# A change to a kernel

A Trainium2 kernel in raw Bass. Each change is traced through the code before it is run; then its result is given, and at the end why.

## The inputs

From the reference program:

~~~python
kernel_name = 'mk_gnn_ffn_d1_gnn_r8_6e23d5'
~~~

The reference program's inputs, by name, type and shape:

~~~text
x: float32 [6250, 256]
src: int32 [100000]
dst: int32 [100000]
edge_attr_256: float32 [100000, 256]
L0_gnn_W1: float32 [512, 256]
L0_gnn_b1: float32 [256]
L0_gnn_W2: float32 [256, 256]
L0_gnn_b2: float32 [256]
L0_gnn_W3: float32 [256, 256]
L0_gnn_b3: float32 [256]
L0_ffn_W_fx: float32 [256, 512]
L0_ffn_b_fx: float32 [512]
L0_ffn_W_x: float32 [256, 512]
L0_ffn_b_x: float32 [512]
L0_ffn_W_slice: float32 [64, 64]
L0_ffn_b_slice: float32 [64]
L0_ffn_W_q: float32 [64, 64]
L0_ffn_W_k: float32 [64, 64]
L0_ffn_W_v: float32 [64, 64]
L0_ffn_W_out: float32 [512, 256]
L0_ffn_b_out: float32 [256]
L0_ffn_temperature: float32 [1, 8, 1, 1]
~~~

## The kernel

This version passes the check below. Parts that the changes do not touch are left out, as marked.

~~~python
from contextlib import ExitStack
import concourse.bass as bass
from concourse import mybir
F32 = mybir.dt.float32
BF16 = mybir.dt.bfloat16
I32 = mybir.dt.int32
ALU = mybir.AluOpType
ACT = mybir.ActivationFunctionType
AX = mybir.AxisListType
P = 128
UNROLL = 4
WINDOW = 64
ROWS_PER_PART = 2
GROUP = P * ROWS_PER_PART
CHUNK_GROUPS = 4
SPLIT = 2
WHOLE = CHUNK_GROUPS - SPLIT
EPS_LN = 1e-5
EPS_NORM = 1e-5
CREDIT = 16
def past(t, n):
    return not isinstance(t, int) or t >= n
def before(t, n):
    return not isinstance(t, int) or t < n
def run_steps(eng, step, total, peel_front, loop_trips):
    first = peel_front * UNROLL
    for t in range(first):
        step(t, t % UNROLL, t // UNROLL)
    with eng.Fori(peel_front, peel_front + loop_trips) as i:
        for s in range(UNROLL):
            step(i * UNROLL + s, s, i)
    for t in range((peel_front + loop_trips) * UNROLL, total):
        step(t, t % UNROLL, t // UNROLL)
def build(nc, x, dst, edges, w1, b1, w2, b2, w3, b3, w_fx, b_fx, w_x, b_x, w_slice, b_slice,
          w_q, w_k, w_v, w_out, b_out, temperature, out):
    N, F = x.shape
    E = edges.shape[0]
    KF = F // P
    H = temperature.shape[1]
    D, G = w_slice.shape
    S = H * G
    PAIRS = S // P
    TILES = -(-N // P)
    NPAD = TILES * P
    LAST_ROWS = N - (TILES - 1) * P
    GROUPS = -(-E // GROUP)
    LAST_EDGES = E - (GROUPS - 1) * GROUP
    LAST_PARTS = LAST_EDGES // ROWS_PER_PART
    CHUNKS = -(-GROUPS // CHUNK_GROUPS)
    CHUNK_EDGES = CHUNK_GROUPS * GROUP
    FULL_CHUNKS = E // CHUNK_EDGES
    TAIL_GROUPS = GROUPS - FULL_CHUNKS * CHUNK_GROUPS
    EDGE_TRIPS = FULL_CHUNKS // UNROLL
    GTILES = -(-GROUPS // P)
    FULL_GTILES = GROUPS // P
    WIDE = 488
    WIDES = -(-(N + WINDOW) // WIDE)
    AGG = WIDE * WIDES
    SCALE = float(D) ** -0.5
    assert F == KF * P and P == 2 * G and D == G and S == 512 and AGG >= N + WINDOW
    assert LAST_EDGES % ROWS_PER_PART == 0 and 2 * EDGE_TRIPS == TILES - 1
    MLP_CHUNKS = (TILES - 1) // 4
    with ExitStack() as ctx:
        def sb(name, shape, dt=F32):
            return ctx.enter_context(nc.sbuf_tensor(name, shape, dt))
        def sem(name):
            return ctx.enter_context(nc.semaphore(name))
        x_sb = sb("x_sb", [P, TILES, F])
# ... lines 69 to 78 left out
        def part(start, size):
            return ring_mem[:, start:start + size]
# ... lines 81 to 109 left out
        SPL = SPLIT * ROWS_PER_PART
        HOT = WHOLE * ROWS_PER_PART
# ... lines 112 to 122 left out
        xn = sb("xn", [P, UNROLL, F])
        xo = xn
        vw = xn[:, :, :]
        ln_t = sb("ln_t", [P, KF, 2 * P])
        w1a_sb = sb("w1a_sb", [P, KF, F])
# ... lines 128 to 150 left out
        bn6 = sb("bn6", [P, UNROLL, 6])
        mv1 = sb("mv1", [P, 2, 2])
        var_e = sb("var_e", [P, UNROLL])
        rstd1 = sb("rstd1", [P, 2])
# ... lines 155 to 168 left out
        ps = ctx.enter_context(nc.psum_tensor("ps", [P, 8, 512], F32))
# ... lines 170 to 192 left out
        bn_done = sem("bn_done")
# ... lines 194 to 196 left out
        xn1_ready = sem("xn1_ready")
        ln_tp = sem("ln_tp")
        ln_t_ready = sem("ln_t_ready")
        h1x_psum = sem("h1x_psum")
        h1x_ready = sem("h1x_ready")
# ... lines 202 to 248 left out
        def upper(v):
            return v.bitcast(BF16)[:, 1::2]
        def tiles_of(t0, n):
            return x_sb[:, bass.ds(t0, n), :]
        @block.sync
        def _(sp):
# ... lines 255 to 264 left out
            sp.dma_start(dst_i[whole:whole + 1, FULL_GTILES, LAST_EDGES:GROUP],
                         row[:, E - (GROUP - LAST_EDGES):E]).then_inc(dst_in, 16)
            def chunk(c, s, i):
                if past(c, UNROLL):
                    sp.wait_ge(sums_ready, c - UNROLL + 1)
                if before(c, FULL_CHUNKS):
                    sp.dma_start(ring[:, s].rearrange("p g k f -> p g (k f)"),
                                 edges[bass.ds(c * CHUNK_EDGES, CHUNK_EDGES), :].rearrange(
                                     "(g p k) f -> p g (k f)", p=P, k=ROWS_PER_PART)).then_inc(edge_in[s], 16)
                else:
                    e0 = FULL_CHUNKS * CHUNK_EDGES
                    e1 = (GROUPS - 1) * GROUP
                    sp.dma_start(ring[:, s, 0:TAIL_GROUPS - 1].rearrange("p g k f -> p g (k f)"),
                                 edges[e0:e1, :].rearrange("(g p k) f -> p g (k f)", p=P,
                                                           k=ROWS_PER_PART)).then_inc(edge_in[s], 16)
                    sp.dma_start(ring[0:LAST_PARTS, s, TAIL_GROUPS - 1].rearrange("p k f -> p (k f)"),
                                 edges[e1:E, :].rearrange("(p k) f -> p (k f)",
                                                          k=ROWS_PER_PART)).then_inc(edge_in[s], 16)
                if s == 0 and before(c, FULL_CHUNKS - 1):
                    if past(c, UNROLL):
                        sp.wait_ge(x_in, i * 16)
                    sp.dma_start(tiles_of(i * 2, 2),
                                 x[bass.ds(i * (2 * P), 2 * P), :].rearrange("(t p) f -> p t f", p=P)
                                 ).then_inc(x_in, 16)
            run_steps(sp, chunk, CHUNKS, 1, EDGE_TRIPS - 1)
            sp.wait_ge(x_clear, 1)
            sp.dma_start(x_sb[0:LAST_ROWS, TILES - 1, :], x[(TILES - 1) * P:N, :]).then_inc(x_tail_in, 16)
            sp.wait_ge(edges_done, 1)
            far = sp.value_load(far_i[0:1, 0:1], min_val=0, max_val=1)
            def reload(g, parts):
                sp.wait_ge(gen_group, g + 1)
                rows = bass.ds(g * GROUP, parts * ROWS_PER_PART)
                sp.dma_start(ring[0:parts, 0, 0].rearrange("p k f -> p (k f)"),
                             edges[rows, :].rearrange("(p k) f -> p (k f)", k=ROWS_PER_PART)).then_inc(gen_e_in, 16)
                sp.dma_start(g_dst[0:parts, :],
                             dst[rows].rearrange("(p k) -> p k", k=ROWS_PER_PART)).then_inc(gen_d_in, 16)
# ... lines 301 to 308 left out
            sp.dma_start(w3_sb, w3.rearrange("(k p) n -> p k n", p=P)).then_inc(w23_in, 16)
            sp.wait_ge(h1x_ready, 2 * (EDGE_TRIPS + 1))
            sp.dma_start(wx, w_x.rearrange("(k p) n -> p k n", p=P)).then_inc(fold_in, 16)
            sp.dma_start(bx_col, b_x.rearrange("(j p) -> p j", p=P), allow_slow_non_contiguous=True).then_inc(fold_in, 16)
# ... lines 313 to 328 left out
            def store(t, s, i):
                if s % 2 == 1:
                    sp.wait_ge(y_ready, t + 1)
                    sp.dma_start(out[bass.ds((t - 1) * P, 2 * P), :].rearrange("(t p) f -> p t f", p=P),
                                 o_sb[:, s - 1:s + 1, :]).then_inc(y_out[s // 2], 16)
                elif isinstance(t, int) and t == TILES - 1:
                    sp.wait_ge(y_ready, TILES)
                    sp.dma_start(out[t * P:N, :], o_sb[0:LAST_ROWS, s, :]).then_inc(y_out[0], 16)
            run_steps(sp, store, TILES, 0, MLP_CHUNKS)
            sp.wait_ge(y_out[0], 16 * (MLP_CHUNKS + 1))
            sp.wait_ge(y_out[1], 16 * MLP_CHUNKS)
        @block.gpsimd
        def _(pool):
# ... lines 342 to 351 left out
            pool.iota(row_no[:, :], [[0, 1]], base=0, channel_multiplier=1,
                      allow_small_or_imprecise_dtypes=True).then_inc(consts, 1)
            pool.memset(agg[:, 1, :], 0.0).then_inc(agg_clear, 1)
            pool.memset(x_sb[:, TILES - 1, :], 0.0).then_inc(x_clear, 1)
            pool.wait_ge(consts, 7)
            def rstd(mv, dest, n, ready, tiles_ready, step_sem, done, count):
                pool.wait_ge(ready, tiles_ready)
                pool.tensor_tensor(var_e[:, 0:n], mv, eps[:, 0:n], ALU.add).then_inc(step_sem, 1)
                pool.wait_ge(step_sem, count)
                pool.tensor_tensor(dest, var_e[:, 0:n], half[:, 0:n], ALU.pow).then_inc(done, 1)
            def ln_pair(i, n):
                rstd(mv1[:, 0:n, 1], rstd1[:, 0:n], n, mv1_ready, i * 2 + n, var1_ready, rstd1_ready, i + 1)
            def low_part(c, b, parts, rows):
                pool.wait_ge(rest_ready, c + 1)
                if past(c, 2):
                    pool.wait_ge(sums_ready, c - 1)
                v = rest[0:parts, b, 0:rows, :].rearrange("p k f -> p (k f)")
                pool.tensor_tensor(low[0:parts, b, 0:rows, :].rearrange("p k f -> p (k f)"), v, upper(v),
                                   ALU.subtract).then_inc(low_ready, 1)
            def chunk(c, s, i):
                if before(c, FULL_CHUNKS - 2):
                    low_part(c + 2, s % 2, P, SPL)
                elif c == FULL_CHUNKS - 2:
                    low_part(c + 2, s % 2, LAST_PARTS, (TAIL_GROUPS - WHOLE) * ROWS_PER_PART)
                if s == 0 and before(c, FULL_CHUNKS - 1):
                    ln_pair(i, 2)
            low_part(0, 0, P, SPL)
            low_part(1, 1, P, SPL)
            run_steps(pool, chunk, CHUNKS, 0, EDGE_TRIPS - 1)
            ln_pair(EDGE_TRIPS, 1)
            pool.wait_ge(h1x_ready, 2 * (EDGE_TRIPS + 1))
            pool.memset(blk_s, 0.0).then_inc(blk_clear, 1)
            pool.wait_ge(edges_done, 2)
            pool.wait_ge(b3_in, 16)
            def add_b3(i, n):
                pool.tensor_tensor(tiles_of(i * 4, n), tiles_of(i * 4, n),
                                   b3_bc.unsqueeze(1).broadcast_to([P, n, F]), ALU.add).then_inc(xb3_ready, 1)
            def rstd_chunk(i, n):
                rstd(mv4[:, 0:n, 1], rstd2[:, bass.ds(i * 4, n)], n, mv2_ready, i * 4 + n, var2_ready,
                     rstd2_ready, i + 1)
            add_b3(0, 4)
            add_b3(1, 4)
            rstd_chunk(0, 4)
            with pool.Fori(1, MLP_CHUNKS - 1) as i:
                add_b3(i + 1, 4)
                pool.wait_ge(rstd2_ready, i)
                rstd_chunk(i, 4)
            add_b3(MLP_CHUNKS, 1)
            pool.wait_ge(rstd2_ready, MLP_CHUNKS - 1)
# ... lines 401 to 405 left out
            def soft_step(t, s, i):
                if past(t, 1) and before(t, TILES + 1):
                    pool.wait_ge(sw_ready, t)
                    pool.wait_ge(sw_summed, t)
                    pool.tensor_tensor(sw_sum, sw_sum, soft[:, (s - 1) % UNROLL, :], ALU.add).then_inc(sw_summed, 1)
                if before(t, TILES):
                    pool.wait_ge(max_ready, t + 1)
                    v = soft[:, s, :].rearrange("p (h g) -> p h g", h=H)
                    pool.tensor_tensor(v, v, mx[:, s, :].unsqueeze(2).broadcast_to([P, H, G]),
                                       ALU.subtract).then_inc(shifted, 1)
            run_steps(pool, soft_step, TILES + 1, 1, (TILES - 1) // UNROLL - 1)
            pool.wait_ge(sw_tp, TILES)
            pool.wait_ge(sw_summed, TILES + 1)
            pool.memset(v_blk, 0.0).then_inc(att_clear, 1)
            pool.memset(a_blk, 0.0).then_inc(att_clear, 1)
            pool.wait_ge(late_in, 16 * 9)
            pool.wait_ge(att_t, 8)
            def residual(t, s, i):
                if past(t, UNROLL):
                    pool.wait_ge(y_ready, t - UNROLL + 1)
                pool.tensor_tensor(xo[:, s, :], x_sb[:, bass.ds(t, 1), :].rearrange("p a f -> p (a f)"),
                                   bout_bc, ALU.add).then_inc(xo_ready, 1)
            run_steps(pool, residual, TILES, 1, MLP_CHUNKS - 1)
        @block.scalar
        def _(act):
            act.dma_start(w1a_sb[:, :, :], w1[0:F, :].rearrange("(k p) n -> p k n", p=P)).then_inc(mlp_in, 16)
            act.dma_start(b1_sb[:, :], b1.rearrange("(m p) -> p m", p=P), allow_slow_non_contiguous=True).then_inc(mlp_in, 16)
            act.dma_start(b2_sb[:, :], b2.rearrange("(m p) -> p m", p=P), allow_slow_non_contiguous=True).then_inc(mlp_in, 16)
            act.wait_ge(mlp_in, 16 * 3)
            def ln_pair(i, n):
                act.wait_ge(ln_tp, i + 1)
                act.activation(ln_t[:, :, 0:n * P], ps[:, 4, :].rearrange("p (k c) -> p k c", k=KF)[:, :, 0:n * P],
                               ACT.Copy).then_inc(ln_t_ready, 1)
                act.wait_ge(h1x_psum, i + 1)
                for m in range(KF):
                    act.activation(h1x[:, m, bass.ds(i * 2 * P, n * P)], ps[:, 5, m * 256:m * 256 + n * P],
                                   ACT.Identity, bias=b1_sb[:, m:m + 1]).then_inc(h1x_ready, 1)
            with act.Fori(0, EDGE_TRIPS) as i:
                ln_pair(i, 2)
            ln_pair(EDGE_TRIPS, 1)
            def relus(i, cols):
                act.wait_ge(h1_sum, i + 1)
                act.activation(h1_t[:, :, 0:cols], h1_t[:, :, 0:cols], ACT.Relu).then_inc(h1_ready, 1)
                act.wait_ge(l2_psum, i + 1)
                for m in range(KF):
                    act.activation(h2_t[:, m, 0:cols], ps[:, 2 + m, 0:cols], ACT.Relu,
                                   bias=b2_sb[:, m:m + 1]).then_inc(h2_ready, 1)
            with act.Fori(0, MLP_CHUNKS) as i:
                relus(i, 4 * P)
            relus(MLP_CHUNKS, P)
            def copy_xn_t(t, b):
                act.wait_ge(tp_ready, t + 1)
                act.activation(xn_t[:, b], ps[:, 2 + b, 0:2 * P].rearrange("p (k n) -> p k n", k=KF),
                               ACT.Copy).then_inc(xn_t_ready, 1)
            def soft_step(t, s, i):
                if past(t, 3):
                    act.wait_ge(sw_tp, t - 2)
                    act.activation(sw_t[:, :, bass.ds((t - 3) * P, P)],
                                   ps[:, 6 + (s - 3) % 2, :].rearrange("p (j n) -> p j n", j=PAIRS),
                                   ACT.Copy).then_inc(sw_t_ready, 1)
                if before(t, TILES - 1):
                    if past(t, 1):
                        act.wait_ge(logits_ready, t)
                    copy_xn_t(t + 1, (s + 1) % 2)
                if before(t, TILES):
                    act.wait_ge(shifted, t + 1)
                    act.activation(soft[:, s, :], soft[:, s, :], ACT.Exp).then_inc(exp_ready, 1)
            copy_xn_t(0, 0)
            run_steps(act, soft_step, TILES + 3, 2, (TILES - 1) // UNROLL - 2)
            act.wait_ge(att_clear, 1)
            act.wait_ge(att_t, 4)
# ... lines 477 to 479 left out
            def stage_step(t, s, i):
                if past(t, UNROLL):
                    act.wait_ge(y_psum, t - UNROLL + 1)
                act.activation(stage[:, s, :].rearrange("p (j n) -> p j n", j=PAIRS),
                               sw_t[:, :, bass.ds(t * P, P)], ACT.Copy).then_inc(staged, 1)
            act.wait_ge(att_t, 8)
            run_steps(act, stage_step, TILES, 1, MLP_CHUNKS - 1)
        @block.vector
        def _(dve):
            done = [0]
            def then(ins):
                ins.then_inc(prep_v, 1)
                done[0] += 1
                return done[0]
# ... lines 494 to 498 left out
            for t in range(GTILES):
                n = then(dve.tensor_scalar(rel_g[:, t, :], dst_f[:, t, :], base_col[:, t:t + 1], None, ALU.subtract))
            dve.wait_ge(prep_v, n)
            dve.wait_ge(prep_v, then(dve.tensor_reduce(far_col[:, :], rel_g, AX.X, ALU.max)))
            then(dve.tensor_reduce(far_one[:, :], far_col[:, :], AX.X, ALU.max))
            dve.wait_ge(prep_t, 1)
            for k in range(ROWS_PER_PART):
                for t in range(GTILES):
                    n = min(P, CHUNKS * CHUNK_GROUPS - t * P)
                    then(dve.tensor_copy(rel[:, t * P:t * P + n, k], ps[:, 6 + k, t * P:t * P + n]))
            dve.wait_ge(prep_t, 2)
            then(dve.tensor_copy(base_i[0:1, :], ps[0:1, 5, :]))
            dve.wait_ge(prep_v, then(dve.tensor_reduce(far_col[0:1, 0:1], ps[0:1, 4, 0:P], AX.X, ALU.max)))
            table = then(dve.tensor_scalar(far_i[0:1, 0:1], far_col[0:1, 0:1], float(WINDOW), None, ALU.is_ge))
            dve.wait_ge(prep_v, table)
            dve.wait_ge(agg_clear, 2)
            dve.wait_ge(consts, 7)
            dve.tensor_scalar(row_ok[:, :], row_no[:, :], float(LAST_ROWS), None, ALU.is_lt).then_inc(groups_added, CREDIT)
            base_regs = [dve.alloc_register(f"base{n}") for n in range(UNROLL * CHUNK_GROUPS)]
            base_of = [None] * len(base_regs)
            def one_hot(dest, c, first, n, done):
                where = rel[:, bass.ds(c * CHUNK_GROUPS + first, n), :].rearrange("p g k -> p (g k)")
                shape = [P, n * ROWS_PER_PART, WINDOW]
                dve.tensor_tensor(dest, iota_w[:, :].unsqueeze(1).broadcast_to(shape),
                                  where.unsqueeze(2).broadcast_to(shape), ALU.is_equal).then_inc(done, 1)
            def hot_whole(c, b):
                one_hot(hot_f[:, b], c, 0, WHOLE, hot_ready)
            def hot_parts(c, b):
                one_hot(hot_b[:, b], c, WHOLE, SPLIT, hot_ready)
            def c_buf(s):
                return s % 2
            def split_rest(c, s, i, parts, rows, loads):
                dve.wait_ge(edge_in[s], i * 16 + loads * 16)
                v = ring[0:parts, s, WHOLE:, :, :].rearrange("p g k f -> p (g k f)")[:, 0:rows * F]
                dve.tensor_tensor(rest[0:parts, c_buf(s), 0:rows, :].rearrange("p k f -> p (k f)"), v, upper(v),
                                  ALU.subtract).then_inc(rest_ready, 1)
            def norm_stats(i, n):
                for a in range(n):
                    dve.bn_stats(bn6[:, a, :], x_sb[:, bass.ds(i * 2 + a, 1), :].rearrange("p a f -> p (a f)")
                                 ).then_inc(bn_done, 1)
                dve.wait_ge(bn_done, i * 2 + n)
                dve.tensor_copy(carrier[:, :], bn6[:, 0, 0:1])
                for a in range(n):
                    dve.bn_aggr(mv1[:, a, :], bn6[:, a, :]).then_inc(mv1_ready, 1)
            def norm_rows(i, n):
                dve.wait_ge(rstd1_ready, i + 1)
                for a in range(n):
                    dve.tensor_scalar(xn[:, a, :], x_sb[:, bass.ds(i * 2 + a, 1), :].rearrange("p a f -> p (a f)"),
                                      mv1[:, a, 0:1], rstd1[:, a:a + 1], ALU.subtract, ALU.mult).then_inc(xn1_ready, 1)
            def chunk(c, s, i):
                if s == 0:
                    dve.load(base_regs, base_i[0:1, bass.ds(i * (UNROLL * CHUNK_GROUPS), UNROLL * CHUNK_GROUPS)])
                    for n, r in enumerate(base_regs):
                        base_of[n] = dve.snap(r, min_val=0, max_val=N)
                dve.wait_ge(sums_ready, c + 1)
                ahead = []
                if before(c, FULL_CHUNKS - 2):
                    trip = i if s < 2 else i + 1
                    ahead.append(lambda: split_rest(c + 2, (s + 2) % UNROLL, trip, P, SPL, 1))
                elif c == FULL_CHUNKS - 2:
                    ahead.append(lambda: split_rest(c + 2, (s + 2) % UNROLL, (c + 2) // UNROLL, LAST_PARTS,
                                                    (TAIL_GROUPS - WHOLE) * ROWS_PER_PART, 2))
                if before(c, CHUNKS - 2):
                    ahead.append(lambda: hot_whole(c + 2, s % 2))
                    ahead.append(lambda: hot_parts(c + 2, s % 2))
                for g in range(CHUNK_GROUPS if before(c, FULL_CHUNKS) else TAIL_GROUPS):
                    dve.wait_ge(groups_added, c * CHUNK_GROUPS + (CREDIT + g))
                    win = agg[:, :, bass.ds(base_of[s * CHUNK_GROUPS + g], WINDOW)]
                    dve.tensor_tensor(win, win, ps[:, s, g * P:(g + 1) * P].rearrange("p (h n) -> p h n", h=KF),
                                      ALU.add).then_inc(groups_added, 1)
                    if ahead:
                        ahead.pop(0)()
                if before(c, FULL_CHUNKS - 1):
                    if s == 0:
                        dve.wait_ge(x_in, i * 16 + 16)
                        norm_stats(i, 2)
                    if s == 1:
                        norm_rows(i, 2)
            for c in range(2):
                hot_whole(c, c)
                split_rest(c, c, 0, P, SPL, 1)
                hot_parts(c, c)
            run_steps(dve, chunk, CHUNKS, 0, EDGE_TRIPS - 1)
            dve.wait_ge(x_tail_in, 16)
            norm_stats(EDGE_TRIPS, 1)
            norm_rows(EDGE_TRIPS, 1)
            dve.wait_ge(groups_added, CREDIT + GROUPS)
            dve.drain().then_inc(edges_done, 1)
            far = dve.value_load(far_i[0:1, 0:1], min_val=0, max_val=1)
            with dve.If(far > 0):
                for n in range(512 // WINDOW):
                    dve.tensor_scalar(g_iota[:, n * WINDOW:(n + 1) * WINDOW], iota_w[:, :], float(n * WINDOW), None,
                                      ALU.add).then_inc(gen_v, 1)
                dve.wait_ge(gen_v, 8)
                dve.drain().then_inc(gen_group, 1)
                PER_GROUP = 3 + WIDES
                def far_group(g, parts):
                    step = g * PER_GROUP + 8
                    dve.wait_ge(gen_d_in, g * 16 + 16)
                    dve.tensor_copy(g_abs[0:parts, :], g_dst[0:parts, :]).then_inc(gen_v, 1)
                    dve.tensor_scalar(g_cov[0:parts, :], rel[0:parts, bass.ds(g, 1), :].rearrange("p g k -> p (g k)"),
                                      float(WINDOW), float(4 * AGG), ALU.is_lt, ALU.mult).then_inc(gen_v, 1)
                    dve.wait_ge(gen_v, step + 2)
                    dve.tensor_tensor(g_abs[0:parts, :], g_abs[0:parts, :], g_cov[0:parts, :], ALU.add).then_inc(gen_v, 1)
                    for w in range(WIDES):
                        dve.wait_ge(gen_v, step + (3 + w))
                        dve.tensor_scalar(g_win[0:parts, :], g_abs[0:parts, :], float(w * WIDE), None,
                                          ALU.subtract).then_inc(gen_v, 1)
                        dve.wait_ge(gen_v, step + (4 + w))
                        for k in range(ROWS_PER_PART):
                            dve.tensor_scalar(g_hot[0:parts, k, :], g_iota[0:parts, :], g_win[0:parts, k:k + 1], None,
                                              ALU.is_equal).then_inc(gen_hot, 1)
                        dve.wait_ge(gen_sums, g * WIDES + (w + 1))
                        view = agg[:, :, w * WIDE:(w + 1) * WIDE]
                        last = dve.tensor_tensor(view, view, ps[:, 0:2, 0:WIDE], ALU.add)
                        last.then_inc(groups_added, 1)
                        dve.wait_ge(groups_added, g * WIDES + (CREDIT + GROUPS + w + 1))
                    dve.memset(g_cov, 0.0).then_inc(gen_group, 1)
# ... lines 617 to 620 left out
            def add_h1(i, cols):
                dve.wait_ge(l1_psum, i + 1)
                dve.tensor_tensor(h1_t[:, :, 0:cols], ps[:, 0:2, 0:cols], h1x[:, :, bass.ds(i * 4 * P, cols)],
                                  ALU.add).then_inc(h1_sum, 1)
            def residual(i, n):
                if past(i, 1):
                    dve.wait_ge(var2_ready, i)
                dve.wait_ge(xb3_ready, i + 1)
# ... lines 629 to 634 left out
                for a in range(n):
                    dve.bn_stats(bn6[:, a, :], x_sb[:, bass.ds(i * 4 + a, 1), :].rearrange("p a f -> p (a f)")
                                 ).then_inc(bn2_done, 1)
                dve.wait_ge(bn2_done, i * 4 + n)
                dve.tensor_copy(carrier[:, :], bn6[:, 0, 0:1])
                for a in range(n):
                    dve.bn_aggr(mv4[:, a, :], bn6[:, a, :]).then_inc(mv2_ready, 1)
                dve.wait_ge(mv2_ready, i * 4 + n)
                dve.tensor_copy(mean2[:, bass.ds(i * 4, n)], mv4[:, 0:n, 0]).then_inc(mean2_ready, 1)
            def heads(v):
                return v.rearrange("p (h g) -> p h g", h=H)
            folded = [0]
            def fold_step(ins):
                ins.then_inc(fold_v, 1)
                folded[0] += 1
                return folded[0]
            dve.wait_ge(h1x_ready, 2 * (EDGE_TRIPS + 1))
            add_h1(0, 4 * P)
            dve.wait_ge(fold_in, 16 * 6)
# ... lines 654 to 666 left out
            for k in range(KF):
                fold_step(dve.tensor_tensor(heads(wc[:, k, :]), heads(ps[:, 6 + k, :]), inv_all, ALU.mult))
            add_h1(MLP_CHUNKS, P)
            residual(MLP_CHUNKS - 1, 4)
            dve.wait_ge(fold_t, 3)
            dve.wait_ge(fold_v, fold_step(dve.tensor_tensor(heads(c_bc), heads(ps[:, 6, :]),
                                                            bsl_bc.unsqueeze(1).broadcast_to([P, H, G]), ALU.add)))
            dve.wait_ge(fold_v, fold_step(dve.tensor_tensor(heads(c_bc), heads(c_bc), inv_all, ALU.mult)))
            residual(MLP_CHUNKS, 1)
            dve.wait_ge(rstd2_ready, MLP_CHUNKS + 1)
            def normalise(t, s):
                if past(t, UNROLL):
                    dve.wait_ge(xn_used, t - UNROLL + 1)
                dve.tensor_scalar(xn[:, s, :], x_sb[:, bass.ds(t, 1), :].rearrange("p a f -> p (a f)"),
                                  mean2[:, bass.ds(t, 1)], rstd2[:, bass.ds(t, 1)], ALU.subtract, ALU.mult
                                  ).then_inc(xn2_ready, 1)
            def soft_step(t, s, i):
                if before(t, TILES - 1):
                    normalise(t + 1, (s + 1) % UNROLL)
                if past(t, 1):
                    r = (s - 1) % UNROLL
                    dve.wait_ge(exp_ready, t)
# ... lines 689 to 691 left out
                    dve.wait_ge(recip_ready, t)
                    if isinstance(t, int) and t == TILES:
                        dve.tensor_scalar(rc[:, r, :], rc[:, r, :], row_ok[:, 0:1], None, ALU.mult).then_inc(recip_ready, 1)
                        dve.wait_ge(recip_ready, t + 1)
                    dve.tensor_tensor(heads(soft[:, r, :]), heads(soft[:, r, :]),
                                      rc[:, r, :].unsqueeze(2).broadcast_to([P, H, G]), ALU.mult).then_inc(sw_ready, 1)
                if before(t, TILES):
                    dve.wait_ge(logits_ready, t + 1)
                    if past(t, UNROLL):
                        dve.wait_ge(sw_tp, t - UNROLL + 1)
                        dve.wait_ge(sw_summed, t - UNROLL + 2)
# ... lines 703 to 706 left out
            normalise(0, 0)
            run_steps(dve, soft_step, TILES + 1, 1, (TILES - 1) // UNROLL - 1)
            n_att = [0]
            def att_step(ins):
                ins.then_inc(att_v, 1)
                n_att[0] += 1
                return n_att[0]
# ... lines 714 to 719 left out
            att_step(dve.tensor_scalar(rnorm, norm, EPS_NORM, None, ALU.add))
            n = att_step(dve.tensor_tensor(nb, bfx_bc, norm.unsqueeze(2).broadcast_to([P, PAIRS, D]), ALU.mult))
            dve.wait_ge(att_v, n)
            n = att_step(dve.reciprocal(rnorm, rnorm))
# ... lines 724 to 728 left out
            dve.wait_ge(att_v, n)
            att_step(dve.tensor_tensor(tok, tok, rnorm.unsqueeze(2).broadcast_to([P, PAIRS, D]), ALU.mult))
            dve.wait_ge(att_t, 3)
            att_step(dve.tensor_copy(tok_t[0:D, :], ps[0:D, 2, :]))
# ... lines 733 to 743 left out
            dve.wait_ge(biased, TILES + 1)
            att_step(dve.tensor_tensor(at3, sp3, att_mx[0:G, :].unsqueeze(2).broadcast_to([G, H, G]), ALU.subtract))
            dve.wait_ge(att_t, 6)
            att_step(dve.tensor_copy(vw, ps[:, 4:6, :].rearrange("p b (j f) -> p (b j) f", f=F)))
# ... lines 748 to 751 left out
            dve.wait_ge(att_v, n)
            att_step(dve.tensor_tensor(at3, at3, att_rc[0:G, :].unsqueeze(2).broadcast_to([G, H, G]), ALU.mult))
            dve.wait_ge(att_t, 7)
            ap = ps[:, 6, 0:PAIRS * G].rearrange("p (j g) -> p j g", j=PAIRS)
# ... lines 756 to 760 left out
            def finish(t, s, i):
                dve.wait_ge(y_psum, t + 1)
                dve.wait_ge(xo_ready, t + 1)
                if past(t, UNROLL):
                    dve.wait_ge(y_out[s // 2], i * 16)
                dve.tensor_tensor(o_sb[:, s, :], ps[:, s, 0:F], xo[:, s, :], ALU.add).then_inc(y_ready, 1)
            run_steps(dve, finish, TILES, 1, MLP_CHUNKS - 1)
        @block.tensor
        def _(pe):
            mm = nc.tensor.matmul
            tr = nc.tensor.transpose
            pe.wait_ge(consts, 7)
# ... lines 773 to 784 left out
            def chunk(c, s, i):
                pe.wait_ge(hot_ready, c * 2 + 2)
                if before(c, FULL_CHUNKS):
                    pe.wait_ge(edge_in[s], i * 16 + 16)
                else:
                    pe.wait_ge(edge_in[s], i * 16 + 32)
                pe.wait_ge(groups_added, c * CHUNK_GROUPS + (CREDIT - (UNROLL - 1) * CHUNK_GROUPS))
                groups = CHUNK_GROUPS if before(c, FULL_CHUNKS) else TAIL_GROUPS
                for g in range(groups):
                    parts = P if before(c, FULL_CHUNKS) or g < groups - 1 else LAST_PARTS
                    if g == WHOLE:
                        pe.wait_ge(low_ready, c + 1)
                    for h in range(KF):
                        cols = slice(h * P, (h + 1) * P)
                        terms = []
                        if g < WHOLE:
                            for k in range(ROWS_PER_PART):
                                terms.append((ring[0:parts, s, g, k, cols],
                                              hot_f[0:parts, s % 2, g * ROWS_PER_PART + k, :]))
                        else:
                            for k in range(ROWS_PER_PART):
                                n = (g - WHOLE) * ROWS_PER_PART + k
                                for v in (upper(ring[0:parts, s, g, k, cols]), upper(rest[0:parts, s % 2, n, cols]),
                                          low[0:parts, s % 2, n, cols]):
                                    terms.append((v, hot_b[0:parts, s % 2, n, :]))
                        for n, (v, hot) in enumerate(terms):
                            last = mm(ps[:, s, g * P + h * WINDOW:g * P + (h + 1) * WINDOW], lhsT=v, rhs=hot,
                                      start=(n == 0), stop=(n == len(terms) - 1))
                last.then_inc(sums_ready, 1)
                if before(c, FULL_CHUNKS - 1):
                    if s == 2:
                        ln_transposes(i, 2)
                    if s == 3:
                        first_layer_x(i, 2)
            def ln_transposes(i, n):
                pe.wait_ge(xn1_ready, i * 2 + n)
                for a in range(n):
                    for k in range(KF):
                        last = tr(ps[:, 4, k * 256 + a * P:k * 256 + (a + 1) * P], xn[:, a, k * P:(k + 1) * P],
                                  ident[:, :])
                last.then_inc(ln_tp, 1)
            def first_layer_x(i, n):
                pe.wait_ge(ln_t_ready, i + 1)
                for m in range(KF):
                    for k in range(KF):
                        last = mm(ps[:, 5, m * 256:m * 256 + n * P], lhsT=w1a_sb[:, k, m * P:(m + 1) * P],
                                  rhs=ln_t[:, k, 0:n * P], start=(k == 0), stop=(k == KF - 1))
                last.then_inc(h1x_psum, 1)
            run_steps(pe, chunk, CHUNKS, 0, EDGE_TRIPS)
            ln_transposes(EDGE_TRIPS, 1)
            first_layer_x(EDGE_TRIPS, 1)
            pe.wait_ge(edges_done, 1)
            far = pe.value_load(far_i[0:1, 0:1], min_val=0, max_val=1)
            def far_group(g, parts):
                pe.wait_ge(gen_e_in, g * 16 + 16)
                for w in range(WIDES):
                    pe.wait_ge(gen_hot, g * (2 * WIDES) + (2 * w + 2))
                    for h in range(KF):
                        for k in range(ROWS_PER_PART):
                            last = mm(ps[:, h, 0:WIDE], lhsT=ring[0:parts, 0, 0, k, h * P:(h + 1) * P],
                                      rhs=g_hot[0:parts, k, 0:WIDE], start=(k == 0), stop=(k == ROWS_PER_PART - 1))
                    last.then_inc(gen_sums, 1)
            with pe.If(far > 0):
                with pe.Fori(0, GROUPS - 1) as g:
                    far_group(g, P)
                far_group(GROUPS - 1, LAST_PARTS)
            pe.wait_ge(edges_done, 2)
            def layer1(i, cols):
                for m in range(KF):
                    for k in range(KF):
                        last = mm(ps[:, m, 0:cols], lhsT=w1b_sb[:, k, m * P:(m + 1) * P],
                                  rhs=agg[:, k, bass.ds(i * 4 * P, cols)], start=(k == 0), stop=(k == KF - 1))
                last.then_inc(l1_psum, 1)
            def layer2(i, cols):
                pe.wait_ge(h1_ready, i + 1)
                for m in range(KF):
                    for k in range(KF):
                        last = mm(ps[:, 2 + m, 0:cols], lhsT=w2_sb[:, k, m * P:(m + 1) * P],
                                  rhs=h1_t[:, k, 0:cols], start=(k == 0), stop=(k == KF - 1))
                last.then_inc(l2_psum, 1)
            def layer3(i, n):
                pe.wait_ge(h2_ready, i * 2 + 2)
                if past(i, 1):
                    pe.wait_ge(x2_ready, i)
                for a in range(n):
                    for k in range(KF):
                        last = mm(ps[:, 4 + a // 2, (a % 2) * F:(a % 2 + 1) * F],
                                  lhsT=h2_t[:, k, a * P:(a + 1) * P], rhs=w3_sb[:, k, :],
                                  start=(k == 0), stop=(k == KF - 1))
                last.then_inc(l3_psum, 1)
# ... lines 875 to 890 left out
            for j in range(PAIRS):
                for k in range(KF):
                    last = mm(ps[:, 6 + k, j * P:(j + 1) * P], lhsT=wx_t[:, k, j, :], rhs=blk_s, start=True, stop=True)
            last.then_inc(fold_t, 1)
            layer2(MLP_CHUNKS - 1, 4 * P)
            layer1(MLP_CHUNKS, P)
            pe.wait_ge(fold_v, 7)
            for j in range(PAIRS):
                last = mm(ps[:, 6, j * P:(j + 1) * P], lhsT=bx_rep[:, j, :], rhs=blk_s, start=True, stop=True)
            last.then_inc(fold_t, 1)
            layer3(MLP_CHUNKS - 1, 4)
            layer2(MLP_CHUNKS, P)
            layer3(MLP_CHUNKS, 1)
            def tp_rows(t, s):
                pe.wait_ge(xn2_ready, t + 1)
                for k in range(KF):
                    last = tr(ps[:, 2 + s % 2, k * P:(k + 1) * P], xn[:, s, k * P:(k + 1) * P], ident[:, :])
                last.then_inc(tp_ready, 1)
            def soft_step(t, s, i):
                r = (s - 3) % UNROLL
                if past(t, 3):
                    pe.wait_ge(sw_ready, t - 2)
                    for k in range(KF):
                        last = mm(ps[:, 4 + k, :], lhsT=xn[:, r, k * P:(k + 1) * P], rhs=soft[:, r, :],
                                  start=isinstance(t, int) and t == 3, stop=isinstance(t, int) and t == TILES + 2)
                    last.then_inc(xn_used, 1)
                if before(t, TILES):
                    pe.wait_ge(xn_t_ready, t + 1)
                    if past(t, 2):
                        pe.wait_ge(biased, t - 1)
                    for k in range(KF):
                        last = mm(ps[:, s % 2, :], lhsT=xn_t[:, s % 2, k, :], rhs=wc[:, k, :],
                                  start=(k == 0), stop=(k == KF - 1))
                    last.then_inc(logits_ready, 1)
                if past(t, 3):
                    if past(t, 5):
                        pe.wait_ge(sw_t_ready, t - 4)
                    for j in range(PAIRS):
                        last = tr(ps[:, 6 + (s - 3) % 2, j * P:(j + 1) * P], soft[:, r, j * P:(j + 1) * P], ident[:, :])
                    last.then_inc(sw_tp, 1)
                if before(t, TILES - 1):
                    tp_rows(t + 1, (s + 1) % UNROLL)
            pe.wait_ge(fold_v, 9)
            tp_rows(0, 0)
            run_steps(pe, soft_step, TILES + 3, 2, (TILES - 1) // UNROLL - 2)
            pe.wait_ge(sw_summed, TILES + 1)
            for j in range(PAIRS):
                last = mm(ps[:, 0, j:j + 1], lhsT=sw_sum[:, j * P:(j + 1) * P], rhs=ones[:, 0:1], start=True, stop=True)
            last.then_inc(att_t, 1)
            pe.wait_ge(att_v, 1)
            pe.wait_ge(late_in, 16 * 9)
            for j in range(PAIRS):
                for k in range(KF):
                    last = mm(ps[:, 1, j * P:(j + 1) * P], lhsT=s_t[:, k, j * P:(j + 1) * P],
                              rhs=wfx_sb[:, k, j * P:(j + 1) * P], start=(k == 0), stop=(k == KF - 1))
            last.then_inc(att_t, 1)
# ... lines 947 to 950 left out
            pe.wait_ge(att_v, 9)
            mm(ps[0:D, 0, :], lhsT=wq_sb[0:D, :], rhs=tok_t[0:D, :], start=True, stop=True)
            mm(ps[0:D, 1, :], lhsT=wk_sb[0:D, :], rhs=tok_t[0:D, :], start=True, stop=True)
            mm(ps[:, 3, :], lhsT=wv2_sb[0:D, :], rhs=tok_t[0:D, :], start=True, stop=True).then_inc(att_t, 1)
            pe.wait_ge(att_a, 1)
            pe.wait_ge(att_v, 10)
            for h in range(H):
                last = mm(ps[0:G, 2, h * G:(h + 1) * G], lhsT=q_t[0:D, h * G:(h + 1) * G],
                          rhs=k_t[0:D, h * G:(h + 1) * G], start=True, stop=True)
            last.then_inc(att_t, 1)
# ... lines 961 to 975 left out
            def project(t, s, i):
                pe.wait_ge(staged, t + 1)
                if past(t, UNROLL):
                    pe.wait_ge(y_ready, t - UNROLL + 1)
                for j in range(PAIRS):
                    last = mm(ps[:, s, 0:F], lhsT=stage[:, s, j * P:(j + 1) * P], rhs=m_blk[:, j, :],
                              start=(j == 0), stop=(j == PAIRS - 1))
                last.then_inc(y_psum, 1)
            run_steps(pe, project, TILES, 1, MLP_CHUNKS - 1)
_INS = ['x', 'dst', 'edge_attr_256', 'L0_gnn_W1', 'L0_gnn_b1', 'L0_gnn_W2', 'L0_gnn_b2', 'L0_gnn_W3', 'L0_gnn_b3',
        'L0_ffn_W_fx', 'L0_ffn_b_fx', 'L0_ffn_W_x', 'L0_ffn_b_x', 'L0_ffn_W_slice', 'L0_ffn_b_slice',
        'L0_ffn_W_q', 'L0_ffn_W_k', 'L0_ffn_W_v', 'L0_ffn_W_out', 'L0_ffn_b_out', 'L0_ffn_temperature']
def kernel(**inputs):
    import numpy as np
    import concourse.bacc as bacc
    from concourse.bass_utils import run_bass_kernel_spmd as run
    nc = bacc.Bacc("TRN2", target_bir_lowering=False, num_devices=1)
    arrays = {f"{n}_in": np.ascontiguousarray(inputs[n]) for n in _INS}
    args = [nc.dram_tensor(n, a.shape, mybir.dt.from_np(a.dtype), kind="ExternalInput").ap()
            for n, a in arrays.items()]
    out = nc.dram_tensor("result", inputs['x'].shape, F32, kind="ExternalOutput").ap()
    build(nc, *args, out)
    return run(nc, [arrays], core_ids=[0]).results[0]["result"]
~~~

## The check

Each version is built for the chip and then run in the instruction-level simulator with its race detector on. The run must end, and the outputs must be finite and agree with the reference within bounds. A version can fail by a data race, a semaphore race, a deadlock, NaN or inf, wrong values, a read of memory that it has not written, or a refusal by the build. The simulator fills memory that was never written with NaN and refuses most reads of bytes that still belong to an earlier tile. The race detector takes semaphore waits and drains, with what follows from them, as order. Queue order serves between TensorE's matmuls and transposes, except in the row-tile case below; on another engine it does not order a compute instruction's write after an earlier compute instruction's read, whatever the distance. It also counts as data races, when nothing orders them, two engines on one PSUM bank and 32-partition quadrant, reads included; two matmuls from different row tiles of one tiling mode into one bank and quadrant; and two Pool instructions in which different Q7 cores both read or both write the same 16 partitions, the cores being counted from each operand's start partition. A wait on an engine's compute instruction covers its earlier compute instructions. Most reads of SBUF or PSUM bytes last written under another tensor's name are refused, padding included.

## Change 1, to the kernel above

~~~diff
--- before.py
+++ after.py
@@ -373,7 +373,7 @@
                     low_part(c + 2, s % 2, P, SPL)
                 elif c == FULL_CHUNKS - 2:
                     low_part(c + 2, s % 2, LAST_PARTS, (TAIL_GROUPS - WHOLE) * ROWS_PER_PART)
-                if s == 0 and before(c, FULL_CHUNKS - 1):
+                if s == 1 and before(c, FULL_CHUNKS - 1):
                     ln_pair(i, 2)
             low_part(0, 0, P, SPL)
             low_part(1, 1, P, SPL)
@@ -436,8 +436,8 @@
                 act.wait_ge(ln_tp, i + 1)
                 act.activation(ln_t[:, :, 0:n * P], ps[:, 4, :].rearrange("p (k c) -> p k c", k=KF)[:, :, 0:n * P],
                                ACT.Copy).then_inc(ln_t_ready, 1)
-                act.wait_ge(h1x_psum, i + 1)
                 for m in range(KF):
+                    act.wait_ge(h1x_psum, i * 2 + (m + 1))
                     act.activation(h1x[:, m, bass.ds(i * 2 * P, n * P)], ps[:, 5, m * 256:m * 256 + n * P],
                                    ACT.Identity, bias=b1_sb[:, m:m + 1]).then_inc(h1x_ready, 1)
             with act.Fori(0, EDGE_TRIPS) as i:
@@ -532,19 +532,18 @@
                 v = ring[0:parts, s, WHOLE:, :, :].rearrange("p g k f -> p (g k f)")[:, 0:rows * F]
                 dve.tensor_tensor(rest[0:parts, c_buf(s), 0:rows, :].rearrange("p k f -> p (k f)"), v, upper(v),
                                   ALU.subtract).then_inc(rest_ready, 1)
-            def norm_stats(i, n):
-                for a in range(n):
-                    dve.bn_stats(bn6[:, a, :], x_sb[:, bass.ds(i * 2 + a, 1), :].rearrange("p a f -> p (a f)")
-                                 ).then_inc(bn_done, 1)
+            def norm_stats(i, a):
+                dve.bn_stats(bn6[:, a, :], x_sb[:, bass.ds(i * 2 + a, 1), :].rearrange("p a f -> p (a f)")
+                             ).then_inc(bn_done, 1)
+            def norm_sums(i, n):
                 dve.wait_ge(bn_done, i * 2 + n)
                 dve.tensor_copy(carrier[:, :], bn6[:, 0, 0:1])
                 for a in range(n):
                     dve.bn_aggr(mv1[:, a, :], bn6[:, a, :]).then_inc(mv1_ready, 1)
-            def norm_rows(i, n):
+            def norm_rows(i, a):
                 dve.wait_ge(rstd1_ready, i + 1)
-                for a in range(n):
-                    dve.tensor_scalar(xn[:, a, :], x_sb[:, bass.ds(i * 2 + a, 1), :].rearrange("p a f -> p (a f)"),
-                                      mv1[:, a, 0:1], rstd1[:, a:a + 1], ALU.subtract, ALU.mult).then_inc(xn1_ready, 1)
+                dve.tensor_scalar(xn[:, a, :], x_sb[:, bass.ds(i * 2 + a, 1), :].rearrange("p a f -> p (a f)"),
+                                  mv1[:, a, 0:1], rstd1[:, a:a + 1], ALU.subtract, ALU.mult).then_inc(xn1_ready, 1)
             def chunk(c, s, i):
                 if s == 0:
                     dve.load(base_regs, base_i[0:1, bass.ds(i * (UNROLL * CHUNK_GROUPS), UNROLL * CHUNK_GROUPS)])
@@ -571,17 +570,21 @@
                 if before(c, FULL_CHUNKS - 1):
                     if s == 0:
                         dve.wait_ge(x_in, i * 16 + 16)
-                        norm_stats(i, 2)
+                    if s < 2:
+                        norm_stats(i, s)
                     if s == 1:
-                        norm_rows(i, 2)
+                        norm_sums(i, 2)
+                    if s >= 2:
+                        norm_rows(i, s - 2)
             for c in range(2):
                 hot_whole(c, c)
                 split_rest(c, c, 0, P, SPL, 1)
                 hot_parts(c, c)
             run_steps(dve, chunk, CHUNKS, 0, EDGE_TRIPS - 1)
             dve.wait_ge(x_tail_in, 16)
-            norm_stats(EDGE_TRIPS, 1)
-            norm_rows(EDGE_TRIPS, 1)
+            norm_stats(EDGE_TRIPS, 0)
+            norm_sums(EDGE_TRIPS, 1)
+            norm_rows(EDGE_TRIPS, 0)
             dve.wait_ge(groups_added, CREDIT + GROUPS)
             dve.drain().then_inc(edges_done, 1)
             far = dve.value_load(far_i[0:1, 0:1], min_val=0, max_val=1)
@@ -811,11 +814,11 @@
                             last = mm(ps[:, s, g * P + h * WINDOW:g * P + (h + 1) * WINDOW], lhsT=v, rhs=hot,
                                       start=(n == 0), stop=(n == len(terms) - 1))
                 last.then_inc(sums_ready, 1)
-                if before(c, FULL_CHUNKS - 1):
-                    if s == 2:
-                        ln_transposes(i, 2)
-                    if s == 3:
-                        first_layer_x(i, 2)
+                if past(c, UNROLL):
+                    if s == 0:
+                        ln_transposes(i - 1, 2)
+                    if s == 1 or s == 2:
+                        first_layer_x(i - 1, 2, s - 1)
             def ln_transposes(i, n):
                 pe.wait_ge(xn1_ready, i * 2 + n)
                 for a in range(n):
@@ -823,16 +826,20 @@
                         last = tr(ps[:, 4, k * 256 + a * P:k * 256 + (a + 1) * P], xn[:, a, k * P:(k + 1) * P],
                                   ident[:, :])
                 last.then_inc(ln_tp, 1)
-            def first_layer_x(i, n):
-                pe.wait_ge(ln_t_ready, i + 1)
-                for m in range(KF):
-                    for k in range(KF):
-                        last = mm(ps[:, 5, m * 256:m * 256 + n * P], lhsT=w1a_sb[:, k, m * P:(m + 1) * P],
-                                  rhs=ln_t[:, k, 0:n * P], start=(k == 0), stop=(k == KF - 1))
+            def first_layer_x(i, n, m):
+                if m == 0:
+                    pe.wait_ge(ln_t_ready, i + 1)
+                else:
+                    pe.wait_ge(h1x_ready, i * 2 + 1)
+                for k in range(KF):
+                    last = mm(ps[:, 5, m * 256:m * 256 + n * P], lhsT=w1a_sb[:, k, m * P:(m + 1) * P],
+                              rhs=ln_t[:, k, 0:n * P], start=(k == 0), stop=(k == KF - 1))
                 last.then_inc(h1x_psum, 1)
-            run_steps(pe, chunk, CHUNKS, 0, EDGE_TRIPS)
+            run_steps(pe, chunk, CHUNKS, 1, EDGE_TRIPS - 1)
+            first_layer_x(EDGE_TRIPS - 1, 2, 1)
             ln_transposes(EDGE_TRIPS, 1)
-            first_layer_x(EDGE_TRIPS, 1)
+            for m in range(KF):
+                first_layer_x(EDGE_TRIPS, 1, m)
             pe.wait_ge(edges_done, 1)
             far = pe.value_load(far_i[0:1, 0:1], min_val=0, max_val=1)
             def far_group(g, parts):
~~~

### Trace

1. Hunks in order.
 - Pool `chunk`: `ln_pair(i, 2)` moves from `s == 0` to `s == 1` (mv1_ready, var1_ready, rstd1_ready; var_e, rstd1).
 - Scalar `ln_pair`: the h1x_psum wait goes inside the m loop with value `i * 2 + (m + 1)` (bank 5, h1x).
 - Vector: `norm_stats` is split into `norm_stats(i, a)` and `norm_sums(i, n)`, and `norm_rows` takes one `a` (bn6, bn_done, carrier, mv1, xn, xn1_ready).
 - Vector `chunk` and tail: stats at s 0 and 1, sums at s 1, rows at s 2 and 3.
 - Tensor `chunk`: transposes of pair i-1 at s 0, its first layer by halves at s 1 and 2, under `past(c, UNROLL)` (banks 4, 5).
 - `first_layer_x(i, n, m)`: one half per call, h1x_psum +1 per half, new wait on h1x_ready. One trip is peeled, and the tail calls are added.

2. Sizes. Write ET for EDGE_TRIPS. The printed sizes give FULL_CHUNKS = 100000 // 1024 = 97 and ET = 97 // 4 = 24, so 4*ET-1 < FULL_CHUNKS-1. Since ET = FULL_CHUNKS // 4, FULL_CHUNKS is at least 4*ET+1. A value of 4*ET+2 would run the s 0 pair one time too many. So FULL_CHUNKS = 4*ET+1. The `c == FULL_CHUNKS - 2` branch prepares chunk FULL_CHUNKS as the tail chunk, so CHUNKS = 4*ET+2: the last two chunks are 4*ET (s 0, full) and 4*ET+1 (s 1, tail).

3. Does each pair occur once on every engine?
 - Vector: `run_steps(dve, chunk, CHUNKS, 0, EDGE_TRIPS - 1)` loops over i = 0..ET-2, then plain c = 4*ET-4..4*ET+1. `before(c, 4*ET)` admits s 0..3 of trip ET-1 and excludes both last chunks. Pairs 0..ET-1, then the single.
 - Pool: s 1 at c = 4*ET-3 is admitted, 4*ET+1 is not. Pairs 0..ET-1, then `ln_pair(EDGE_TRIPS, 1)`.
 - Tensor: peeled c 0..3 do nothing. The loop i = 1..ET-1 transposes pairs 0..ET-2. c = 4*ET transposes pair ET-1, c = 4*ET+1 does its m 0, and the call after the steps does m 1. Then come the single's transpose and two halves. All counts agree.

4. Semaphore values. h1x_psum reaches 2i+1 and 2i+2 for pair i; Scalar waits for exactly those, 1 and 2 first, 2*ET+1 and 2*ET+2 last. h1x_ready still ends at `2 * (EDGE_TRIPS + 1)`, the number other engines wait for. bn_done: pair i ends at 2i+2 and the single at 2*ET+1, which is `i * 2 + n` each time. mv1_ready has the same sequence. xn1_ready is 2i+2 after s 3, the value of `pe.wait_ge(xn1_ready, i * 2 + n)` when called with i-1. Each of these semaphores has one incrementing engine.

5. Bank 5 by halves: can Tensor write m 1 while Scalar reads m 0 in the same bank? Scalar now reads after only the first half. `pe.wait_ge(h1x_ready, i * 2 + 1)` stands before the m 1 matmuls and is met only by Scalar's m 0 activation of pair i. In reverse, m 0 of pair i+1 against Scalar's m 1 read of pair i: `ln_t_ready >= i+2` comes from an activation queued after that read, so the wait covers it. Scalar's m 1 read has its own wait for 2i+2. No collision. The `start` flag of m 1 clears bits over the whole bank, but not data, as the Trainium skill's PSUM page says, and the m 0 group is already finished.

6. Bank 4 and ln_t. Transposes of pair i at trip i+1, s 0 follow `ln_t_ready >= i` taken by m 0 of pair i-1, so Scalar's read of bank 4 is done. Scalar overwrites ln_t after `ln_tp >= i+1`, from a transpose queued after both halves of pair i-1. At the end, half 1 of pair ET-1 stands before `ln_transposes(EDGE_TRIPS, 1)`, preserving this.

7. xn lives longer. Does `norm_rows(i, 0)` at s 2 overwrite rows of pair i-1 while they are transposed? The transposes of i-1 are issued after chunk 4i and before chunk 4i+1. Vector at s 2 has passed `sums_ready >= 4i+3`, met by chunk 4i+2, later in Tensor's order. Covered. For the single: Vector has waited for sums_ready 4*ET+2, and the transposes of ET-1 precede chunk 4*ET+1.

8. Same-engine reuse on Vector. `bn_aggr` of pair i+1 writes mv1[:,1] after `norm_rows(i, 1)` reads it at s 3. Queue order does not count here. Between them, at trip i+1, group g=1 waits `groups_added` for the g=0 add, issued after that read, and so covers it. The tail is covered in the same way by chunks 4*ET and 4*ET+1. bn6: `bn_stats` of pair i+1 follows the rstd1_ready wait, which rests on mv1_ready from both bn_aggr. bn_aggr itself reads after `bn_done >= 2i+2`. carrier is rewritten only after these covers. `norm_rows` reads mv1 and rstd1 behind rstd1_ready >= i+1 in both calls.

9. Pool's buffers. rstd1 for pair i+1 is written after mv1_ready 2i+4, whose bn_aggr is queued after `norm_rows(i, 1)`. var_e is rewritten after the same wait, and Vector had seen rstd1_ready i+1, the pow that read var_e, before issuing those. Both ordered.

10. x_sb: `dve.wait_ge(x_in, i * 16 + 16)` at s 0 precedes stats at s 0 and 1 and rows at s 2 and 3. Nothing printed overwrites these tiles in the phase.

11. Is there a cycle? Pool at s 1 first does `low_part(4i+3)`, needing rest_ready 4i+4 from Vector's chunk 4i+1 and sums_ready 4i+2. Then mv1_ready 2i+2 comes from the end of Vector's chunk 4i+1. Vector needs sums_ready 4i+3 next, so Tensor's chunk 4i+2 needs low_ready 4i+3, given by Pool at s 0. Vector at the end of s 2 waits for rstd1, which Pool can now produce. Tensor at s 0 of trip i+1 waits for xn rows that Vector issues at the end of chunk 4i+3, needing only sums already given. At s 2 it waits for Scalar's m 0, needing only the s 1 increment. In the tail: half 1 of ET-1, transposes behind xn1_ready 2*ET+1, halves behind ln_t_ready ET+1 and h1x_ready 2*ET+1, each fed by an engine not waiting on Tensor beyond that point. No cycle.

12. Later reuse. Pair ET-1's first layer may now run past edges_done. The single's already did, using w1a_sb, ln_t, and banks 4 and 5. Printed reuse of w_x storage waits for h1x_ready full. The alias layout and some loads (lines 69 to 168, 301 to 308) are left out. `first_layer_x(i - 1, ...)` is loop arithmetic like the existing `(t - 3) * P`, with i at least 1.

13. Weighing. No fault follows from the printed lines. The riskiest access is the m 1 matmul into bank 5 beside Scalar's m 0 read, closed by `pe.wait_ge(h1x_ready, i * 2 + 1)`. Second is the later xn rewrite, closed by the sums_ready wait. The remaining doubt is unseen aliases. The version is expected to pass.

Verdict before the run: it passes the check (chance of passing: 92 in 100).

### Result

The version passed the check.

## Why change 1 passed

A near version failed with a data race:

~~~text
PsumBankConflict: PSUM bank conflict (core 0): Activation READ(ps) and the earlier PE WRITE(ps) both use PSUM bank 5, partitions 0-31, and nothing orders them: the earlier instruction is PE instruction #3328 and engine Activation is only synchronized with PE instructions through #3327.
Prior Instruction I-2588 :  PE Matmult wait:S[ln_t_ready]>=24 out=[dt.float32@ps_set+2560:[[4096, 128], [1, 256]]] in=[dt.float32@ln_t_set:[[512, 128], [1, 256]], dt.float32@w1a_sb_set:[[512, 128], [1, 128]]] start_tensor_calc=True stop_tensor_calc=False tile_size=(128, 128) tile_position=(0, 0) 
[cut]
~~~

From that version to this one:

~~~diff
--- before.py
+++ after.py
@@ -837,5 +837,4 @@
                 last.then_inc(h1x_psum, 1)
             run_steps(pe, chunk, CHUNKS, 1, EDGE_TRIPS - 1)
-            first_layer_x(EDGE_TRIPS - 1, 2, 0)
             first_layer_x(EDGE_TRIPS - 1, 2, 1)
             ln_transposes(EDGE_TRIPS, 1)
~~~

The easiest place to break was the changed handover of bank 5, where each half is now counted separately. Scalar reads half m after `act.wait_ge(h1x_psum, i * 2 + (m + 1))`. This holds only if Tensor issues each half exactly once. The steps after the loop give half 0 of the last pair at the tail chunk with s 1, so only `first_layer_x(EDGE_TRIPS - 1, 2, 1)` is owed afterwards.

The near version also issued `first_layer_x(EDGE_TRIPS - 1, 2, 0)`. Its message shows a matmul waiting for `ln_t_ready` 24, so i is 23 and EDGE_TRIPS is 24. The matmul writes at offset 2560, which is bank 5 half 0, 256 columns wide, and it is #3328. Scalar is ordered only through #3327. Likely #3327 ends the first half 0, which raises `h1x_psum` to 47 and releases Scalar's first read. The repeat has only the `ln_t_ready` wait, already met, so nothing keeps it off that read. By the code it would also raise the count to 48 before half 1 was written (consequence not run).

The deciding rule is that Tensor and Scalar may not use one bank and quadrant unordered. The message and the Trainium skill's PSUM page both state it. Here half 1 waits for `h1x_ready` 47, after Scalar's half 0 read.

On a chip. No chip run of this version is shown, and a pass in the simulator leaves that open.

The trace in hindsight. The forecast was right. Step 3 decided it: "c = 4*ET+1 does its m 0, and the call after the steps does m 1" shows that no half is repeated, and step 5 closes bank 5 in both directions. With EDGE_TRIPS 24 the last pair's half counts are 47 and 48, as step 4's formula gives, and step 2's formula gives 98 chunks. Step 12 left the aliases and some loads open because their lines are left out; the pass settles these for the checker only.

To carry over. When work moves to a later loop slot and is split into separately counted parts, list which parts the remainder steps already issue before reading the calls after the loop, since a repeated part both writes the bank again without order and advances the count.
